# Causal latent attention block followed by a top-two routed expert feed-forward

A Trainium2 kernel in raw Bass, and a series of changes to it. Each change is traced through the code, then its result is given.

The kernel runs one program per engine, and named semaphores order the five programs over three phases. In the attention phase `in_fours` peels the first eight and the last items and runs the others four to a `Fori` trip; the tensor engine makes scores in the two `SC` banks, transposes each head's probabilities through the single bank `PT`, and reads the copies from the four-slot ring `probsT`, which the scalar and vector engines fill. Every two items form a pair that the vector engine routes with the 30 operations of `ROUTE`, and the Pool engine then scatters the pair's rows into per-expert queues in `queue_d`, counted on `queued`. The second phase takes blocks of 256 queue rows through the chosen expert and scatters the results to `y_d`. The last phase weights the two expert outputs, adds them to `x12`, normalises the sum and stores `out`.

## The inputs

The reference program's inputs, by name, type and shape:

~~~text
L0_attn_x: float32 [32, 256, 128]
L0_attn_wq: float32 [128, 1024]
L0_attn_wk_down: float32 [128, 64]
L0_attn_wv_down: float32 [128, 64]
L0_attn_wk_up: float32 [32, 128]
L0_attn_wv_up: float32 [32, 128]
L0_attn_wo: float32 [1024, 128]
L0_ffn_g1: float32 [128]
L0_ffn_be1: float32 [128]
L0_ffn_mix_w: float32 [128, 128]
L0_ffn_mix_b: float32 [128]
L0_ffn_g2: float32 [128]
L0_ffn_be2: float32 [128]
L0_ffn_router_w: float32 [128, 8]
L0_ffn_w1: float32 [8, 128, 512]
L0_ffn_b1: float32 [8, 512]
L0_ffn_w2: float32 [8, 512, 128]
L0_ffn_b2: float32 [8, 128]
~~~

## The kernel

This version passes the check below. Parts that the changes do not touch are left out, as marked.

~~~python
from contextlib import ExitStack
import concourse.bass as bass
from concourse import mybir
F32 = mybir.dt.float32
I32 = mybir.dt.int32
U32 = mybir.dt.uint32
F32R = mybir.dt.float32r
BF16 = mybir.dt.bfloat16
ALU = mybir.AluOpType
ACT = mybir.ActivationFunctionType
AX = mybir.AxisListType
P = 128
EPS = 1e-5
MASKED = -1e30
NOWHERE = 1e6
HEADS = 8
GROUPS = 2
REP = HEADS // GROUPS
LAT = 32
EXPERTS = 8
BLOCK = 2 * P
ROW = 132
ACT_HEADS = (0, 2, 4, 6)
PROJECT_SLOTS = (0, 2, 3, 4, 5, 6, 7)
class Item:
    def __init__(self, group, off, count, size=4):
        self.group, self.off, self.count, self.size = group, off, count, size
        self.parity, self.slot = off % 2, off % 4
    def shift(self, d):
        return Item(self.group, self.off + d, self.count, self.size)
    def pair_shift(self, d):
        return Item(self.group, self.off // 2 + d, self.count // 2, self.size // 2)
    def exists(self):
        return not isinstance(self.group, int) or 0 <= self.size * self.group + self.off < self.count
    def n(self, per, k=0):
        return self.group * (self.size * per) + (self.off * per + k) if per else k
    def uses(self, per=16, ring=2):
        return self.group * (self.size // ring * per) + (self.off // ring + 1) * per
def wait(eng, sem, value):
    if not isinstance(value, int) or value > 0:
        eng.wait_ge(sem, value)
def wait_apart(eng, sem, value, apart):
    if not isinstance(value, int) or value > 0:
        eng.wait_ge(sem, value)
        eng.sem_inc(apart)
def in_fours(eng, count, step, before=1, after=1, first=1):
    for i in range(-before, 4 * first):
        step(Item(0, i, count))
    with eng.Fori(first, count // 4 - 1) as j:
        for off in range(4):
            step(Item(j, off, count))
    for i in range(count - 4, count + after):
        step(Item(0, i, count))
def build(nc, x, wq, wk_down, wv_down, wk_up, wv_up, wo, g1, be1, mix_w, mix_b, g2, be2, router_w, w1, b1, w2, b2, out):
    NB, T, D = x.shape
    F = w1.shape[2]
    FT = F // P
    QT = T // P
    assert D == P and QT == 2 and NB % 4 == 0 and FT == 4
    TILES = NB * QT
    SCALE = float(P) ** -0.5
    HB = HEADS
    x_t = x.rearrange("b (t p) d -> b p t d", p=P)
    out_t = out.rearrange("b (t p) d -> b p t d", p=P)
    TOKENS = NB * T
    REGION = TOKENS + BLOCK
    BLOCKS = 2 * TOKENS // BLOCK + EXPERTS
    SPARE = EXPERTS * REGION
    assert BLOCKS % 4 == 0
    queue_d = nc.dram_tensor("queue_scratch", [SPARE + EXPERTS * BLOCK, ROW], F32).ap()
    y_d = nc.dram_tensor("y_scratch", [2 * TOKENS, D], F32).ap()
    y_t = y_d.rearrange("(k b t p) d -> b p k t d", k=2, b=NB, p=P)
    with ExitStack() as ctx:
        stay, attention = ctx.enter_context(ExitStack()), ExitStack()
        def sb(name, shape, dt=F32, part=None):
            return (part or stay).enter_context(nc.sbuf_tensor(name, shape, dt))
        def sem(name):
            return ctx.enter_context(nc.semaphore(name))
        bank = [ctx.enter_context(nc.psum_tensor(f"bank{i}", [P, 512], F32)) for i in range(8)]
        SC, PT, YL, PA, PC = bank[0:2], bank[2], bank[3], bank[4:6], bank[6:8]
# ... lines 81 to 139 left out
        rr1 = sb("rr1", [P, QT], part=attention)
        x1 = sb("x1", [P, QT, D], part=attention)
        x1c = sb("x1c", [P, QT, D], part=attention)
        x1T = sb("x1T", [P, T], part=attention)
        x2 = sb("x2", [P, QT, D], part=attention)
        st2 = sb("st2", [P, QT, 6], part=attention)
        mv2 = sb("mv2", [P, QT, 2], part=attention)
        ve2 = sb("ve2", [P, QT], part=attention)
        r2 = sb("r2", [P, QT], part=attention)
        z2_all = sb("z2_all", [P, TILES, D], part=attention)
        z2 = sb("z2", [P, QT, D], part=attention)
        z2T = sb("z2T", [P, T], part=attention)
        logits = sb("logits", [P, 2, QT, EXPERTS], part=attention)
        RT = 2 * QT
        small = [P, RT, EXPERTS]
        shifted = sb("shifted", small, part=attention)
        expd = sb("expd", small, part=attention)
        gate = sb("gate", small, part=attention)
        equal = sb("equal", small, part=attention)
# ... lines 159 to 165 left out
        rank0 = sb("rank0", [P, RT], part=attention)
        rank1 = sb("rank1", [P, RT], part=attention)
        ranks = sb("ranks", [P, 2, RT, EXPERTS], part=attention)
        counts = sb("counts", [P, EXPERTS, RT], part=attention)
        totals = sb("totals", [P, EXPERTS, RT], part=attention)
        keep = sb("keep", [P, EXPERTS, RT], part=attention)
        base = sb("base", [P, EXPERTS], part=attention)
        place = sb("place", small, part=attention)
        picked = sb("picked", small, part=attention)
        slots = sb("slots", [P, 2, RT], U32, part=attention)
        first_expert = sb("first_expert", [P, RT], part=attention)
        stage = sb("stage", [P, RT, ROW], part=attention)
        steps_of = sb("steps_of", [P, TOKENS // BLOCK], part=attention)
        block_no = sb("block_no", [P, BLOCKS], part=attention)
        region = sb("region", [P, EXPERTS], part=attention)
        amount = sb("amount", [P, EXPERTS], part=attention)
        filled = sb("filled", [P, EXPERTS, TOKENS // BLOCK], part=attention)
        n_blocks = sb("n_blocks", [P, EXPERTS], part=attention)
        ones8 = sb("ones8", [P, EXPERTS], part=attention)
        ends = sb("ends", [P, EXPERTS], part=attention)
        past = sb("past", [P, BLOCKS, EXPERTS], part=attention)
# ... lines 187 to 202 left out
        st3 = sb("st3", [P, QT, 6])
        mv3 = sb("mv3", [P, 2, QT, 2])
        ve3 = sb("ve3", [P, QT])
        r3 = sb("r3", [P, 2, QT])
        mr3 = sb("mr3", [P, QT])
        nb3 = sb("nb3", [P, 2, QT])
        o_sb = sb("o_sb", [P, 2, QT, D])
        names = ("w_in0 w_in1 w_in2 w_in3 w_in4 const_ready set_pe set_act set_dve xq_in0 xq_in1 xr_in0 xr_in1 "
                 "s1_pe s1_act s1_dve sc_done max_done exp_done pt_done pt_act pt_dve pv_done "
                 "a_pe a_act a_dve a_pool b_pe b_act b_dve b_pool r_pe r_act r_dve r_pool queued pads_sent "
                 "plan_dve apart_pool apart_pe apart_dve apart_sp xb_in0 xb_in1 xb_in2 xb_in3 t_done zt_done w1_moved up_done silu_done "
                 "down_done y_read dest_done y_sent0 y_sent1 y_sent2 y_sent3 yv_in0 yv_in1 fin_dve fin_pool fin_act o_out0 o_out1").split()
        S = {n: sem(n) for n in names}
        xq_in = [S["xq_in0"], S["xq_in1"]]
        xr_in = [S["xr_in0"], S["xr_in1"]]
        xb_in = [S[f"xb_in{i}"] for i in range(4)]
        y_sent = [S[f"y_sent{i}"] for i in range(4)]
        yv_in = [S["yv_in0"], S["yv_in1"]]
        o_out = [S["o_out0"], S["o_out1"]]
        w_in = [S[f"w_in{i}"] for i in range(5)]
        const_ready, set_pe, set_act, set_dve = (S[n] for n in "const_ready set_pe set_act set_dve".split())
        s1_pe, s1_act, s1_dve = S["s1_pe"], S["s1_act"], S["s1_dve"]
        sc_done, max_done, exp_done, pt_done, pv_done = (S[n] for n in "sc_done max_done exp_done pt_done pv_done".split())
        pt_act, pt_dve = S["pt_act"], S["pt_dve"]
        a_pe, a_act, a_dve, a_pool = (S[n] for n in "a_pe a_act a_dve a_pool".split())
        b_pe, b_act, b_dve, b_pool = (S[n] for n in "b_pe b_act b_dve b_pool".split())
        r_pe, r_act, r_dve, r_pool = (S[n] for n in "r_pe r_act r_dve r_pool".split())
        queued, pads_sent, plan_dve = S["queued"], S["pads_sent"], S["plan_dve"]
        t_done, zt_done, w1_moved, up_done = (S[n] for n in "t_done zt_done w1_moved up_done".split())
        silu_done, down_done, y_read, dest_done = (S[n] for n in "silu_done down_done y_read dest_done".split())
        fin_dve, fin_pool, fin_act = (S[n] for n in "fin_dve fin_pool fin_act".split())
        NA = len(ACT_HEADS)
        ND = HEADS - NA
        S1 = 7
        A_PE, A_ACT, A_DVE, A_POOL = 3, 2, 7, 9
        B_PE, B_ACT, B_DVE, B_POOL = 3, 2, 9, 4
        R_DVE, R_POOL = 30, 3
        PLAN = 15
        SET_DVE = 17
        CONSTS = 19
        LAG = dict(after=6, first=2)
        def copied(eng, b, h):
            if h in ACT_HEADS:
                wait(eng, pt_act, b.n(NA, sum(k <= h for k in ACT_HEADS)))
            else:
                wait(eng, pt_dve, b.n(ND, sum(k <= h and k not in ACT_HEADS for k in range(HEADS))))
        def lag(b, h, d):
            return b.shift((h - d) // HEADS), (h - d) % HEADS
        block = ctx.enter_context(nc.Block())
        @block.sync
        def _(sp):
# ... lines 254 to 268 left out
            def step(i):
                c, p = i.shift(1), i.shift(1).parity
                if c.exists():
                    wait(sp, s1_pe, c.n(S1, 1 - 2 * S1))
                    sp.dma_start(xq[:, p], x_t[dyn(c)]).then_inc(xq_in[p], 16)
                c, p = i, i.parity
                if c.exists():
                    wait(sp, a_dve, c.n(A_DVE, 3 - 2 * A_DVE))
                    sp.dma_start(xr[:, p], x_t[dyn(c)]).then_inc(xr_in[p], 16)
            def dyn(c):
                return c.n(1)
            sp.wait_ge(const_ready, CONSTS)
            for n in range(EXPERTS):
                sp.dma_start(queue_d[SPARE + n * BLOCK:SPARE + (n + 1) * BLOCK, :].rearrange("(m p) d -> p m d", p=P),
                             pad_rows[:]).then_inc(pads_sent, 16)
            in_fours(sp, NB, step, **LAG)
            sp.wait_ge(plan_dve, 1)
            for e in range(EXPERTS):
                end = sp.value_load(pads_i[0:1, e:e + 1], min_val=0, max_val=SPARE - BLOCK)
                sp.dma_start(queue_d[bass.ds(end, BLOCK), :].rearrange("(m p) d -> p m d", p=P),
                             pad_rows[:]).then_inc(pads_sent, 16)
            sp.wait_ge(pads_sent, 2 * EXPERTS * 16)
            sp.wait_ge(queued, 16 * 2 * TILES)
            sp.wait_ge(plan_dve, PLAN)
            def step(i):
                c, p = i, i.slot
                if c.exists():
                    row = sp.value_load(rows_i[0:1, bass.ds(c.n(1), 1)], min_val=0, max_val=SPARE + (EXPERTS - 1) * BLOCK)
                    wait_apart(sp, t_done, c.n(1, -3), S["apart_sp"])
                    wait_apart(sp, dest_done, c.n(2, -6), S["apart_sp"])
                    sp.dma_start(xb[:, p], queue_d[bass.ds(row, BLOCK), :].rearrange("(m p) d -> p m d", p=P)
                                 ).then_inc(xb_in[p], 16)
# ... lines 301 to 303 left out
            def step(i):
                c, p = i.shift(2), i.shift(2).parity
                if c.exists():
                    wait(sp, fin_dve, c.n(8, 4 - 16))
                    for k in range(2):
                        sp.dma_start(yv[:, p, k], y_t[dyn(c)][:, k]).then_inc(yv_in[p], 16)
                c, p = i.shift(-1), i.shift(-1).parity
                if c.exists():
                    wait(sp, fin_act, c.n(2, 2))
                    sp.dma_start(out_t[dyn(c)], o_sb[:, p]).then_inc(o_out[p], 16)
            in_fours(sp, NB, step, before=2, after=1)
            for p in range(2):
                sp.wait_ge(o_out[p], 16 * NB // 2)
        @block.gpsimd
        def _(pool):
            def const(ins):
                ins.then_inc(const_ready, 1)
            def ramp(t, pattern, start=0, by_row=0):
                const(pool.iota(t, pattern=pattern, base=start, channel_multiplier=by_row,
                                allow_small_or_imprecise_dtypes=True))
# ... lines 324 to 326 left out
            ramp(iota_down[:], [[-1, EXPERTS]], start=EXPERTS)
            const(pool.memset(earlier[:], 1.0))
            const(pool.memset(ones_bf[:], 1.0))
            const(pool.memset(pad_rows[:], 0.0))
            const(pool.memset(keep[:], 1.0))
            const(pool.memset(ones8[:], 1.0))
            ramp(region[:], [[REGION, EXPERTS]])
            ramp(steps_of[:], [[BLOCK, TOKENS // BLOCK]])
            ramp(block_no[:], [[1, BLOCKS]])
            const(pool.memset(stage[:], 0.0))
            pool.wait_ge(const_ready, 13)
            const(pool.affine_select(out=ident[:], in_=ident[:], compare_op=ALU.not_equal, fill=1.0,
                                     base=0, pattern=[[-1, P]], channel_multiplier=1))
            const(pool.affine_select(out=mask_bf[:], in_=mask_bf[:], compare_op=ALU.is_ge, fill=MASKED,
                                     base=0, pattern=[[-1, P]], channel_multiplier=1))
            const(pool.affine_select(out=earlier[:], in_=earlier[:], compare_op=ALU.is_ge, fill=0.0,
                                     base=-1, pattern=[[1, P]], channel_multiplier=-1))
            const(pool.memset(pad_rows[:, :, D:D + 1], NOWHERE))
            ramp(stage[:, :, D], [[P, RT]], start=-RT * P, by_row=1)
            pool.wait_ge(const_ready, 18)
            pool.tensor_copy(ident_bf[:], ident[:]).then_inc(const_ready, 1)
            def wait(eng, sem, value):
                wait_apart(eng, sem, value, S["apart_pool"])
            def fetch(q):
                if not q.exists():
                    return
                wait(pool, queued, q.n(16 * 2 * RT))
                wait(pool, r_dve, q.n(R_DVE, R_DVE))
                pool.tensor_copy(stage[:, :, 0:D], z2_all[:, bass.ds(q.n(RT), RT), :]).then_inc(r_pool, 1)
                pool.tensor_scalar(stage[:, :, D], stage[:, :, D], float(RT * P), None, ALU.add,
                                   ALU.bypass).then_inc(r_pool, 1)
                pool.tensor_copy(stage[:, :, D + 1], first_expert[:]).then_inc(r_pool, 1)
                wait(pool, r_pool, q.n(R_POOL, R_POOL))
            def enqueue(q, which):
                if not q.exists():
                    return
                for n in which:
                    k, t = divmod(n, RT)
                    pool.indirect_dma_start(
                        out=queue_d, out_offset=bass.IndirectOffsetOnAxis(ap=slots[:, k, t:t + 1], axis=0),
                        in_=stage[:, t, :], in_offset=None, bounds_check=SPARE - 1, oob_is_err=False,
                    ).then_inc(queued, 16)
            def step(i):
                even = i.parity == 0
                q = i.pair_shift(-3)
                if even:
                    fetch(q)
                c = i.shift(-2)
                if c.exists():
                    wait(pool, b_dve, c.n(B_DVE, 6))
                    pool.tensor_scalar(ve2[:], mv2[:, :, 1], EPS, None, ALU.add, ALU.bypass).then_inc(b_pool, 1)
                    wait(pool, b_pool, c.n(B_POOL, 1))
                    pool.tensor_tensor(r2[:], ve2[:], half_neg[:], ALU.pow).then_inc(b_pool, 1)
                    pool.tensor_tensor(x12[:, bass.ds(c.n(QT), QT), :], x1[:], x2[:], ALU.add).then_inc(b_pool, 1)
                    wait(pool, b_dve, c.n(B_DVE, 8))
                    pool.tensor_copy(z2_all[:, bass.ds(c.n(QT), QT), :], z2[:]).then_inc(b_pool, 1)
                enqueue(q, range(0, 3) if even else range(6, 8))
                c = i.shift(-1)
                if c.exists():
                    wait(pool, a_dve, c.n(A_DVE, 7))
                    pool.tensor_scalar(ve1[:], mv1[:, :, 1], EPS, None, ALU.add, ALU.bypass).then_inc(a_pool, 1)
                    wait(pool, a_pool, c.n(A_POOL, 1))
                    pool.tensor_tensor(r1[:], ve1[:], half_neg[:], ALU.pow).then_inc(a_pool, 1)
                    wait(pool, b_pool, c.n(B_POOL))
                    pool.tensor_tensor(x1[:], a_sb[:], mv1[:, :, 0].unsqueeze(2).broadcast_to([P, QT, D]),
                                       ALU.subtract).then_inc(a_pool, 1)
                    wait(pool, a_pool, c.n(A_POOL, 3))
                    pool.tensor_tensor(x1[:], x1[:], r1[:].unsqueeze(2).broadcast_to([P, QT, D]),
                                       ALU.mult).then_inc(a_pool, 1)
                    wait(pool, a_pool, c.n(A_POOL, 4))
                    pool.tensor_tensor(x1c[:], x1[:], c1[:].unsqueeze(1).broadcast_to([P, QT, D]),
                                       ALU.add).then_inc(a_pool, 1)
                    pool.tensor_tensor(u1[:, 0], mv1[:, :, 1], r1[:], ALU.mult).then_inc(a_pool, 1)
                    wait(pool, a_pool, c.n(A_POOL, 6))
                    pool.tensor_tensor(u1[:, 1], u1[:, 0], r1[:], ALU.mult).then_inc(a_pool, 1)
                    wait(pool, a_pool, c.n(A_POOL, 7))
                    pool.tensor_scalar(u1[:, 2], u1[:, 1], EPS, None, ALU.add, ALU.bypass).then_inc(a_pool, 1)
                    wait(pool, a_pool, c.n(A_POOL, 8))
                    pool.tensor_tensor(rr1[:], u1[:, 2], half_neg[:], ALU.pow).then_inc(a_pool, 1)
                if even:
                    enqueue(q, range(3, 6))
            in_fours(pool, NB, step, **LAG)
            def step(i):
                c, p = i, i.slot
                if c.exists():
                    wait(pool, y_read, c.n(1, 1))
                    wait(pool, dest_done, c.n(2, 2))
                    for m in range(2):
                        pool.indirect_dma_start(
                            out=y_d, out_offset=bass.IndirectOffsetOnAxis(ap=dest[:, p, m:m + 1], axis=0),
                            in_=yb[:, p, m, :], in_offset=None, bounds_check=2 * TOKENS - 1, oob_is_err=False,
                        ).then_inc(y_sent[p], 16)
            in_fours(pool, BLOCKS, step, before=0, after=0)
            def step(i):
                c, p = i, i.parity
                if c.exists():
                    wait(pool, fin_dve, c.n(8, 8))
                    wait(pool, fin_act, c.n(2, -2))
                    pool.tensor_scalar(ve3[:], mv3[:, p, :, 1], EPS, None, ALU.add, ALU.bypass).then_inc(fin_pool, 1)
                    wait(pool, fin_pool, c.n(4, 1))
                    pool.tensor_tensor(r3[:, p], ve3[:], half_neg[:], ALU.pow).then_inc(fin_pool, 1)
                    wait(pool, fin_pool, c.n(4, 2))
                    pool.tensor_tensor(mr3[:], mv3[:, p, :, 0], r3[:, p], ALU.mult).then_inc(fin_pool, 1)
                    wait(pool, fin_pool, c.n(4, 3))
                    pool.tensor_scalar(nb3[:, p], mr3[:], -1.0, None, ALU.mult, ALU.bypass).then_inc(fin_pool, 1)
            in_fours(pool, NB, step, before=0, after=0)
        @block.tensor
        def _(pe):
# ... lines 435 to 481 left out
            def transpose_probs(b, h):
                wait(pe, exp_done, b.n(HB, h + 1))
                copied(pe, *lag(b, h, 1))
                for n in range(3):
                    ins = tr(PT[:, n * P:(n + 1) * P], probs[:, h % 4, n * P:(n + 1) * P], ident[:])
                ins.then_inc(pt_done, 1)
            def values(b, h):
# ... lines 489 to 491 left out
                if h == 0:
                    wait(pe, s1_dve, b.n(S1, 7))
                    wait(pe, a_dve, b.n(A_DVE, 2 - A_DVE))
                o = YL[LAT * r:LAT * (r + 1), :]
                pt = probsT[:, h % 4, :]
# ... lines 497 to 500 left out
            def s1(c, slot):
# ... lines 502 to 506 left out
                if k == 0:
                    wait(pe, xq_in[p], c.uses())
                    for t in range(QT):
                        ins = tr(pa[:, t * P:(t + 1) * P], xq[:, p, t], ident[:])
# ... lines 511 to 528 left out
            def after(b, slot):
                c = b.shift(-1)
                if c.exists() and slot == 1:
                    wait(pe, a_act, c.n(A_ACT, 1))
                    wait(pe, b_act, c.n(B_ACT, 1 - B_ACT))
                    for g in range(GROUPS):
                        for t in range(QT):
                            ins = tr(PC[0][:, (g * QT + t) * P:(g * QT + t + 1) * P],
                                     recb[:, t, g * REP:(g + 1) * REP].rearrange("p h l -> p (h l)"), ident[:])
                    ins.then_inc(a_pe, 1)
                if c.exists() and slot == 4:
                    wait(pe, a_dve, c.n(A_DVE, 2))
                    for t in range(QT):
                        for g in range(GROUPS):
                            ins = mm(PC[0][:, t * P:(t + 1) * P], ylT[:, g, t * P:(t + 1) * P], wvo[:, g, :],
                                     start=g == 0, stop=g == GROUPS - 1)
                    ins.then_inc(a_pe, 1)
                if c.exists() and slot == 7:
                    wait(pe, a_pool, c.n(A_POOL, 4))
                    for t in range(QT):
                        ins = tr(PC[0][:, t * P:(t + 1) * P], x1[:, t], ident[:])
                    ins.then_inc(a_pe, 1)
                c = b.shift(-2)
                if c.exists() and slot == 1:
                    wait(pe, b_dve, c.n(B_DVE))
                    wait(pe, b_act, c.n(B_ACT, 1))
                    for t in range(QT):
                        ins = mm(PC[1][:, t * P:(t + 1) * P], x1T[:, t * P:(t + 1) * P], m1[:], start=True, stop=True)
                    ins.then_inc(b_pe, 1)
                q = b.pair_shift(-2)
                if q.exists() and b.parity == 1 and slot == 3:
                    wait(pe, r_dve, q.n(R_DVE, 17))
                    wait(pe, b_dve, b.shift(-2).n(B_DVE, 2) if b.shift(-2).exists() else 0)
                    hot = both_hot[:].rearrange("p t e -> p (t e)")
                    n = RT * EXPERTS
                    mm(PC[1][:, 0:n], earlier[:], hot, start=True, stop=True)
                    mm(PC[1][:, n:2 * n], ones_bf[:], hot, start=True, stop=True).then_inc(r_pe, 1)
                if c.exists() and slot == 4:
                    wait(pe, b_dve, c.n(B_DVE, 8))
                    q = b.pair_shift(-2)
                    wait(pe, r_dve, (q.n(R_DVE, 18) if b.parity == 1 else q.n(R_DVE, 18 - R_DVE)) if q.exists() or
                         b.parity == 0 else 0)
                    for t in range(QT):
                        ins = tr(PC[1][:, t * P:(t + 1) * P], z2[:, t], ident[:])
                    ins.then_inc(b_pe, 1)
                if c.exists() and slot == 6:
                    wait(pe, b_act, c.n(B_ACT, 2))
                    for t in range(QT):
                        ins = mm(PC[1][:, t * EXPERTS:(t + 1) * EXPERTS], z2T[:, t * P:(t + 1) * P], rg[:],
                                 start=True, stop=True)
                    ins.then_inc(b_pe, 1)
            def step(b):
                for h in range(HEADS):
                    bb, hh = lag(b, h, -1)
                    if bb.exists():
                        scores(bb, hh)
                    bb, hh = lag(b, h, 4)
                    if bb.exists():
                        values(bb, hh)
                    s1(b.shift(1), h)
                    after(b, h)
                    bb, hh = lag(b, h, 2)
                    if bb.exists():
                        transpose_probs(bb, hh)
# ... lines 593 to 595 left out
            def expert_of(eng, c):
                return eng.value_load(experts_i[0:1, bass.ds(c.n(1), 1)], min_val=0, max_val=EXPERTS - 1)
            def rows_to_columns(c):
                p = c.parity
                wait(pe, xb_in[c.slot], c.uses(ring=4))
                wait(pe, zt_done, c.n(1, -1))
                for m in range(2):
                    ins = tr(bank[6 + p][:, m * P:(m + 1) * P], xb[:, c.slot, m, 0:D], ident[:])
                ins.then_inc(t_done, 1)
# ... lines 605 to 626 left out
            def step(i):
                if i.shift(1).exists():
                    rows_to_columns(i.shift(1))
                if i.exists():
                    up(i)
                if i.shift(-1).exists():
                    down(i.shift(-1))
            in_fours(pe, BLOCKS, step, before=1, after=1)
        @block.scalar
        def _(act):
# ... lines 637 to 645 left out
            def exps(b, h):
                p, bk = b.parity, SC[h % 2]
                wait(act, max_done, b.n(HB, h + 1))
                wait(act, pt_done, b.n(HB, h - 3))
                for t in range(QT):
                    ins = nc.scalar.activation(probs[:, h % 4, t * P:(t + 1 + t) * P], bk[:, t * T:t * T + (t + 1) * P],
                                               ACT.Exp, bias=negm[:, p, t, h:h + 1], accum_out=sums[:, p, t, h:h + 1])
                ins.then_inc(exp_done, 1)
            def copy_probs(b, h):
                if h in ACT_HEADS:
                    wait(act, pt_done, b.n(HB, h + 1))
                    wait(act, pv_done, b.n(HB, h - 3))
                    cp(probsT[:, h % 4, :], PT[:, 0:3 * P]).then_inc(pt_act, 1)
# ... lines 659 to 674 left out
            def after(b, slot):
# ... lines 676 to 687 left out
                if c.exists() and slot == 5:
                    wait(act, b_pe, c.n(B_PE, 2))
                    cp(z2T[:], PC[1][:, 0:T]).then_inc(b_act, 1)
                q = b.pair_shift(-2)
                if q.exists() and b.parity == 0 and slot == 2:
                    wait(act, r_dve, q.n(R_DVE, 2))
                    nc.scalar.activation(expd[:], shifted[:], ACT.Exp).then_inc(r_act, 1)
            def step(b):
                for h in range(HEADS):
                    bb, hh = lag(b, h, 3)
                    if bb.exists():
                        copy_probs(bb, hh)
                    bb, hh = lag(b, h, 1)
                    s1(bb.shift(1), hh)
                    if b.exists():
                        exps(b, h)
                    after(b, h)
            in_fours(act, NB, step, **LAG)
            def step(i):
                c, p = i.shift(1), i.shift(1).parity
                if c.exists():
                    wait(act, t_done, c.n(1, 1))
                    wait(act, up_done, c.n(2, -2))
                    cp(zT[:, p], bank[6 + p][:, 0:BLOCK]).then_inc(zt_done, 1)
                c, p = i, i.parity
                if c.exists():
                    for f in range(FT):
                        if f % 2 == 0:
                            wait(act, up_done, c.n(2, f // 2 + 1))
                        if f == 0:
                            wait(act, down_done, c.n(1, -1))
                        nc.scalar.activation(hT[:, p, f, :],
                                             bank[2 * p + f // 2][:, (f % 2) * BLOCK:(f % 2 + 1) * BLOCK],
                                             ACT.Silu, bias=w1_cur[:, p, F + f:F + f + 1]).then_inc(silu_done, 1)
            in_fours(act, BLOCKS, step, before=1, after=0)
            def step(i):
                c, p = i, i.parity
                if c.exists():
                    wait(act, fin_pool, c.n(4, 4))
                    wait(act, o_out[p], c.uses() - 16)
                    for t in range(QT):
                        nc.scalar.activation(o_sb[:, p, t], acc[:, p, t], ACT.Identity, bias=nb3[:, p, t:t + 1],
                                             scale=r3[:, p, t:t + 1]).then_inc(fin_act, 1)
            in_fours(act, NB, step, before=0, after=0)
        @block.vector
        def _(dve):
            v = nc.vector
            links = [0]
            def link(ins):
                links[0] += 1
                ins.then_inc(set_dve, 1)
                dve.wait_ge(set_dve, links[0])
# ... lines 740 to 767 left out
            def maxes(b, h):
                p, bk = b.parity, SC[h % 2]
                wait(dve, sc_done, b.n(HB, h + 1))
                for t in range(QT):
                    ins = v.tensor_reduce(negm[:, p, t, h:h + 1], bk[:, t * T:t * T + (t + 1) * P], axis=AX.X,
                                          op=ALU.max, negate=True)
                ins.then_inc(max_done, 1)
            def copy_probs(b, h):
                if h not in ACT_HEADS:
                    wait(dve, pt_done, b.n(HB, h + 1))
                    wait(dve, pv_done, b.n(HB, h - 3))
                    v.tensor_copy(probsT[:, h % 4, :], PT[:, 0:3 * P]).then_inc(pt_dve, 1)
# ... lines 780 to 800 left out
            def latents(b, slot):
                c = b.shift(-1)
                if c.exists() and slot == 3:
                    wait(dve, a_act, c.n(A_ACT, 2))
                    wait(dve, pv_done, c.n(HB, HEADS))
                    v.tensor_tensor(ylT[:].rearrange("p g t -> p (g t)"), YL[:, :],
                                    rs_sb[:].rearrange("p g t -> p (g t)"), ALU.mult).then_inc(a_dve, 1)
            def stats(src, st, mv, done, value, between=lambda: None):
                between()
                wait(dve, done, value(0))
                for t in range(QT):
                    v.bn_stats(st[:, t], src[:, t]).then_inc(done, 1)
                between()
                wait_apart(dve, done, value(2), S["apart_dve"])
                for t in range(QT):
                    v.bn_aggr(mv[:, t], st[:, t]).then_inc(done, 1)
            def after(b, slot, between):
                c = b.shift(-1)
                if c.exists() and slot == 0:
                    wait(dve, exp_done, c.n(HB, HEADS))
                    v.reciprocal(recips[:], sums[:, c.parity]).then_inc(a_dve, 1)
                if c.exists() and slot == 5:
                    wait(dve, a_pe, c.n(A_PE, 2))
                    wait(dve, xr_in[c.parity], c.uses())
                    v.tensor_tensor(a_sb[:], PC[0][:, 0:T].rearrange("p (t d) -> p t d", t=QT), xr[:, c.parity],
                                    ALU.add).then_inc(a_dve, 1)
                    stats(a_sb, st1, mv1, a_dve, lambda k: c.n(A_DVE, 3 + k), between)
                c = b.shift(-2)
                if c.exists() and slot == 2:
                    wait(dve, b_pe, c.n(B_PE, 1))
                    wait(dve, a_pool, c.n(A_POOL, 9))
                    wait(dve, b_pool, c.n(B_POOL))
                    for t in range(QT):
                        v.scalar_tensor_tensor(x2[:, t], PC[1][:, t * P:(t + 1) * P], rr1[:, t:t + 1], x1c[:, t],
                                               ALU.mult, ALU.add).then_inc(b_dve, 1)
                    stats(x2, st2, mv2, b_dve, lambda k: c.n(B_DVE, 2 + k), between)
                if c.exists() and slot == 3:
                    wait(dve, b_pool, c.n(B_POOL, 2))
                    for t in range(QT):
                        v.tensor_scalar(z2[:, t], x2[:, t], mv2[:, t, 0:1], r2[:, t:t + 1],
                                        ALU.subtract, ALU.mult).then_inc(b_dve, 1)
                if c.exists() and slot == 7:
                    wait(dve, b_pe, c.n(B_PE, 3))
                    v.tensor_tensor(logits[:, c.parity],
                                    PC[1][:, 0:QT * EXPERTS].rearrange("p (t e) -> p t e", t=QT),
                                    rb[:].unsqueeze(1).broadcast_to([P, QT, EXPERTS]), ALU.add).then_inc(b_dve, 1)
            down8 = iota_down[:].unsqueeze(1).broadcast_to(small)
            def over(t):
                return t.unsqueeze(2).broadcast_to(small)
            def by_expert(t):
                return t.rearrange("p t e -> p e t")
            pair_logits = logits[:].rearrange("p b t e -> p (b t) e")
            ROUTE = [
# ... lines 854 to 871 left out
                lambda q: v.tensor_copy(counts[:], by_expert(ranks[:, 1])),
                lambda q: v.tensor_tensor(counts[:, :, 0], counts[:, :, 0], base[:], ALU.add),
                lambda q: v.tensor_tensor_scan(totals[:].rearrange("p e t -> p (e t)"),
                                               keep[:].rearrange("p e t -> p (e t)"),
                                               counts[:].rearrange("p e t -> p (e t)"), 0.0, ALU.mult, ALU.add),
                lambda q: v.tensor_tensor(place[:], ranks[:, 0], totals[:].rearrange("p e t -> p t e"), ALU.add),
                lambda q: v.tensor_tensor(place[:], place[:], ranks[:, 1], ALU.subtract),
                lambda q: v.tensor_copy(base[:], totals[:, :, RT - 1]),
                lambda q: v.tensor_tensor(picked[:], first_hot[:], place[:], ALU.mult),
                lambda q: v.tensor_reduce(slots[:, 0], picked[:], axis=AX.X, op=ALU.add),
                lambda q: v.tensor_tensor(picked[:], second_hot[:], place[:], ALU.mult),
                lambda q: v.tensor_reduce(slots[:, 1], picked[:], axis=AX.X, op=ALU.add),
                lambda q: v.tensor_scalar(first_expert[:], rank0[:], -1.0, float(EXPERTS), ALU.mult, ALU.add),
                lambda q: v.tensor_copy(weights[:, :, bass.ds(q.n(RT), RT)], top_w[:]),
            ]
            assert len(ROUTE) == R_DVE
            BY_SLOT = (1, 2, 2, 4, 6, 8, 10, 12, 14, 16, 17, 17, 21, 24, 27, 30)
            def route(b, k):
                q = b.pair_shift(-2)
                if not q.exists():
                    return
                wait(dve, r_dve, q.n(R_DVE, k))
                if k == 0:
                    wait(dve, b_dve, b.shift(-4 - b.parity).shift(1).n(B_DVE, B_DVE))
                if k == 2:
                    wait(dve, r_act, q.n(1, 1))
                if k == 17:
                    wait(dve, r_pe, q.n(1, 1))
                if k == 25:
                    wait(dve, queued, q.n(16 * 2 * RT))
                with nc.allow_low_precision(reason="rows of the queues are whole numbers below 2 ** 24"):
                    ROUTE[k](q).then_inc(r_dve, 1)
            def step(b):
                for h in range(HEADS):
                    at = b.parity * HEADS + h
                    left = list(range(BY_SLOT[at - 1] if at else 0, BY_SLOT[at]))
                    def between():
                        if left:
                            route(b, left.pop(0))
                    latents(b, h)
                    bb, hh = lag(b, h, 3)
                    if bb.exists():
                        copy_probs(bb, hh)
                    if len(left) > 3:
                        between()
                    bb, hh = lag(b, h, -1)
                    if bb.exists():
                        maxes(bb, hh)
                    between()
                    bb, hh = lag(b, h, 1)
                    s1(bb.shift(1), hh)
                    between()
                    after(b, h, between)
                    while left:
                        between()
            in_fours(dve, NB, step, **LAG)
            planned = [0]
            def plan(ins):
                planned[0] += 1
                ins.then_inc(plan_dve, 1)
                dve.wait_ge(plan_dve, planned[0])
            dve.wait_ge(r_dve, R_DVE * NB // 2)
            plan(v.tensor_copy(pads_i[:], base[0:1, :]))
            plan(v.scalar_tensor_tensor(amount[:], region[:], -1.0, base[:], ALU.mult, ALU.add))
# ... lines 936 to 954 left out
            def expert_of(c):
                return dve.value_load(experts_i[0:1, bass.ds(c.n(1), 1)], min_val=0, max_val=EXPERTS - 1)
            def step(i):
                c, p = i.shift(1), i.shift(1).parity
                if c.exists():
                    e = expert_of(c)
                    wait(dve, up_done, c.n(2, -2))
                    wait(dve, silu_done, c.n(FT, -FT))
                    v.tensor_copy(w1_cur[:, p], w1_sb[:, bass.ds(e, 1), :].rearrange("p e f -> p (e f)")
                                  ).then_inc(w1_moved, 1)
                c, p = i, i.slot
                if c.exists():
                    wait(dve, xb_in[p], c.uses(ring=4))
                    wait(dve, dest_done, c.n(2))
                    v.tensor_scalar(other[:], xb[:, p, :, D + 1], block_expert[:, bass.ds(c.n(1), 1)], float(TOKENS),
                                    ALU.not_equal, ALU.mult).then_inc(dest_done, 1)
                    wait(dve, dest_done, c.n(2, 1))
                    wait(dve, y_sent[p], c.uses(32, ring=4) - 32)
                    v.tensor_tensor(dest[:, p], other[:], xb[:, p, :, D], ALU.add).then_inc(dest_done, 1)
                c, p = i.shift(-1), i.shift(-1).parity
                if c.exists():
                    e = expert_of(c)
                    wait(dve, down_done, c.n(1, 1))
                    wait(dve, y_sent[c.slot], c.uses(32, ring=4) - 32)
                    v.tensor_tensor(yb[:, c.slot],
                                    bank[4 + p][:, 0:2 * D].rearrange("p (m d) -> p m d", m=2),
                                    b2_bc[:, bass.ds(e, 1), :].broadcast_to([P, 2, D]),
                                    ALU.add).then_inc(y_read, 1)
            in_fours(dve, BLOCKS, step, before=1, after=1)
            def step(i):
                c, p = i, i.parity
                if not c.exists():
                    return
                wait(dve, yv_in[p], c.uses(32))
                wait(dve, fin_act, c.n(2, -2))
                for t in range(QT):
                    tile = bass.ds(c.n(QT, t), 1)
                    v.scalar_tensor_tensor(acc1[:, t], yv[:, p, 0, t], weights[:, 0, tile],
                                           x12[:, tile, :].rearrange("p a d -> p (a d)"),
                                           ALU.mult, ALU.add).then_inc(fin_dve, 1)
                wait(dve, fin_dve, c.n(8, 2))
                for t in range(QT):
                    tile = bass.ds(c.n(QT, t), 1)
                    v.scalar_tensor_tensor(acc[:, p, t], yv[:, p, 1, t], weights[:, 1, tile], acc1[:, t],
                                           ALU.mult, ALU.add).then_inc(fin_dve, 1)
                stats(acc[:, p], st3, mv3[:, p], fin_dve, lambda k: c.n(8, 4 + k))
            in_fours(dve, NB, step, before=0, after=0)
_INS = ['L0_attn_x', 'L0_attn_wq', 'L0_attn_wk_down', 'L0_attn_wv_down', 'L0_attn_wk_up', 'L0_attn_wv_up', 'L0_attn_wo',
        'L0_ffn_g1', 'L0_ffn_be1', 'L0_ffn_mix_w', 'L0_ffn_mix_b', 'L0_ffn_g2', 'L0_ffn_be2', 'L0_ffn_router_w',
        'L0_ffn_w1', 'L0_ffn_b1', 'L0_ffn_w2', 'L0_ffn_b2']
def kernel(**inputs):
# ... lines 1006 to 1010 left out
    for name in _INS:
        a = np.ascontiguousarray(inputs[name])
        arrays[f"in_{name}"] = a
        args.append(nc.dram_tensor(f"in_{name}", a.shape, mybir.dt.from_np(a.dtype), kind="ExternalInput").ap())
    shape = inputs["L0_attn_x"].shape
    args.append(nc.dram_tensor("out_0", shape, F32, kind="ExternalOutput").ap())
# ... lines 1017 to 1020 left out
~~~

## The check

Each version is built for the chip and then run in the instruction-level simulator with its race detector on. The run must end, and the outputs must be finite and agree with the reference within bounds. A version can fail by a data race (a PSUM bank conflict among them), a semaphore race, a deadlock, NaN or inf, wrong values, a read of memory that it has not written, or a refusal by the build. The simulator fills memory that was never written with NaN and refuses most reads of bytes that still belong to an earlier tile.

## Change 1, to the kernel above

~~~diff
--- before.py
+++ after.py
@@ -20,7 +20,7 @@
 EXPERTS = 8
 BLOCK = 2 * P
 ROW = 132
-ACT_HEADS = (0, 2, 4, 6)
+ACT_HEADS = (0, 2, 4, 5, 6)
 PROJECT_SLOTS = (0, 2, 3, 4, 5, 6, 7)
 class Item:
     def __init__(self, group, off, count, size=4):
@@ -146,7 +146,7 @@
         mv2 = sb("mv2", [P, QT, 2], part=attention)
         ve2 = sb("ve2", [P, QT], part=attention)
         r2 = sb("r2", [P, QT], part=attention)
-        z2_all = sb("z2_all", [P, TILES, D], part=attention)
+        rows_all = sb("rows_all", [P, TILES, ROW], part=attention)
         z2 = sb("z2", [P, QT, D], part=attention)
         z2T = sb("z2T", [P, T], part=attention)
         logits = sb("logits", [P, 2, QT, EXPERTS], part=attention)
@@ -172,9 +172,8 @@
         base = sb("base", [P, EXPERTS], part=attention)
         place = sb("place", small, part=attention)
         picked = sb("picked", small, part=attention)
-        slots = sb("slots", [P, 2, RT], U32, part=attention)
-        first_expert = sb("first_expert", [P, RT], part=attention)
-        stage = sb("stage", [P, RT, ROW], part=attention)
+        slots = sb("slots", [P, 2, 2, RT], U32, part=attention)
+        stage = sb("stage", [P, 2, RT, ROW], part=attention)
         steps_of = sb("steps_of", [P, TOKENS // BLOCK], part=attention)
         block_no = sb("block_no", [P, BLOCKS], part=attention)
         region = sb("region", [P, EXPERTS], part=attention)
@@ -236,7 +235,7 @@
         S1 = 7
         A_PE, A_ACT, A_DVE, A_POOL = 3, 2, 7, 9
         B_PE, B_ACT, B_DVE, B_POOL = 3, 2, 9, 4
-        R_DVE, R_POOL = 30, 3
+        R_DVE = 30
         PLAN = 15
         SET_DVE = 17
         CONSTS = 19
@@ -333,7 +332,7 @@
             ramp(region[:], [[REGION, EXPERTS]])
             ramp(steps_of[:], [[BLOCK, TOKENS // BLOCK]])
             ramp(block_no[:], [[1, BLOCKS]])
-            const(pool.memset(stage[:], 0.0))
+            const(pool.memset(rows_all[:, :, D:], 0.0))
             pool.wait_ge(const_ready, 13)
             const(pool.affine_select(out=ident[:], in_=ident[:], compare_op=ALU.not_equal, fill=1.0,
                                      base=0, pattern=[[-1, P]], channel_multiplier=1))
@@ -342,7 +341,7 @@
             const(pool.affine_select(out=earlier[:], in_=earlier[:], compare_op=ALU.is_ge, fill=0.0,
                                      base=-1, pattern=[[1, P]], channel_multiplier=-1))
             const(pool.memset(pad_rows[:, :, D:D + 1], NOWHERE))
-            ramp(stage[:, :, D], [[P, RT]], start=-RT * P, by_row=1)
+            ramp(rows_all[:, :, D], [[P, TILES]], by_row=1)
             pool.wait_ge(const_ready, 18)
             pool.tensor_copy(ident_bf[:], ident[:]).then_inc(const_ready, 1)
             def wait(eng, sem, value):
@@ -350,21 +349,23 @@
             def fetch(q):
                 if not q.exists():
                     return
-                wait(pool, queued, q.n(16 * 2 * RT))
                 wait(pool, r_dve, q.n(R_DVE, R_DVE))
-                pool.tensor_copy(stage[:, :, 0:D], z2_all[:, bass.ds(q.n(RT), RT), :]).then_inc(r_pool, 1)
-                pool.tensor_scalar(stage[:, :, D], stage[:, :, D], float(RT * P), None, ALU.add,
-                                   ALU.bypass).then_inc(r_pool, 1)
-                pool.tensor_copy(stage[:, :, D + 1], first_expert[:]).then_inc(r_pool, 1)
-                wait(pool, r_pool, q.n(R_POOL, R_POOL))
+                wait(pool, b_pool, q.n(2 * B_POOL, 2 * B_POOL))
+                if isinstance(q.group, int):
+                    pool.sem_inc(r_pool)
+                    return
+                wait(pool, queued, q.n(16 * 2 * RT, -16 * 2 * RT))
+                pool.tensor_copy(stage[:, q.parity], rows_all[:, bass.ds(q.n(RT), RT), :]).then_inc(r_pool, 1)
+                wait(pool, r_pool, q.n(1, 1))
             def enqueue(q, which):
                 if not q.exists():
                     return
                 for n in which:
                     k, t = divmod(n, RT)
+                    row = rows_all[:, q.n(RT, t), :] if isinstance(q.group, int) else stage[:, q.parity, t, :]
                     pool.indirect_dma_start(
-                        out=queue_d, out_offset=bass.IndirectOffsetOnAxis(ap=slots[:, k, t:t + 1], axis=0),
-                        in_=stage[:, t, :], in_offset=None, bounds_check=SPARE - 1, oob_is_err=False,
+                        out=queue_d, out_offset=bass.IndirectOffsetOnAxis(ap=slots[:, q.parity, k, t:t + 1], axis=0),
+                        in_=row, in_offset=None, bounds_check=SPARE - 1, oob_is_err=False,
                     ).then_inc(queued, 16)
             def step(i):
                 even = i.parity == 0
@@ -379,7 +380,7 @@
                     pool.tensor_tensor(r2[:], ve2[:], half_neg[:], ALU.pow).then_inc(b_pool, 1)
                     pool.tensor_tensor(x12[:, bass.ds(c.n(QT), QT), :], x1[:], x2[:], ALU.add).then_inc(b_pool, 1)
                     wait(pool, b_dve, c.n(B_DVE, 8))
-                    pool.tensor_copy(z2_all[:, bass.ds(c.n(QT), QT), :], z2[:]).then_inc(b_pool, 1)
+                    pool.tensor_copy(rows_all[:, bass.ds(c.n(QT), QT), 0:D], z2[:]).then_inc(b_pool, 1)
                 enqueue(q, range(0, 3) if even else range(6, 8))
                 c = i.shift(-1)
                 if c.exists():
@@ -878,10 +879,10 @@
                 lambda q: v.tensor_tensor(place[:], place[:], ranks[:, 1], ALU.subtract),
                 lambda q: v.tensor_copy(base[:], totals[:, :, RT - 1]),
                 lambda q: v.tensor_tensor(picked[:], first_hot[:], place[:], ALU.mult),
-                lambda q: v.tensor_reduce(slots[:, 0], picked[:], axis=AX.X, op=ALU.add),
+                lambda q: v.tensor_reduce(slots[:, q.parity, 0], picked[:], axis=AX.X, op=ALU.add),
                 lambda q: v.tensor_tensor(picked[:], second_hot[:], place[:], ALU.mult),
-                lambda q: v.tensor_reduce(slots[:, 1], picked[:], axis=AX.X, op=ALU.add),
-                lambda q: v.tensor_scalar(first_expert[:], rank0[:], -1.0, float(EXPERTS), ALU.mult, ALU.add),
+                lambda q: v.tensor_reduce(slots[:, q.parity, 1], picked[:], axis=AX.X, op=ALU.add),
+                lambda q: v.tensor_scalar(rows_all[:, bass.ds(q.n(RT), RT), D + 1], rank0[:], -1.0, float(EXPERTS), ALU.mult, ALU.add),
                 lambda q: v.tensor_copy(weights[:, :, bass.ds(q.n(RT), RT)], top_w[:]),
             ]
             assert len(ROUTE) == R_DVE
@@ -898,7 +899,7 @@
                 if k == 17:
                     wait(dve, r_pe, q.n(1, 1))
                 if k == 25:
-                    wait(dve, queued, q.n(16 * 2 * RT))
+                    wait(dve, queued, q.n(16 * 2 * RT, -16 * 2 * RT))
                 with nc.allow_low_precision(reason="rows of the queues are whole numbers below 2 ** 24"):
                     ROUTE[k](q).then_inc(r_dve, 1)
             def step(b):
~~~

The change gives head 5's `probsT` copy to the scalar engine, keeps queue rows in `rows_all`, and double-buffers `stage` and `slots`, with peeled steps scattering straight from `rows_all`. Two things are to be checked: whether the `queued` values awaited in `fetch` and at `k == 25` imply completion of every scatter reading the half to be overwritten, and whether `r_pool` counts agree across peeled and looped steps.

A pair makes eight scatters, each `.then_inc(queued, 16)`, so a pair adds 128. At `k == 25` the vector engine awaits 128(q - 1). For pair 2 that is 128, and the next write is to `slots[:, 0, 0]`, which pair 0's scatters read. Pair 1's scatters need `r_dve` at 60, `b_pool` at 16, `r_pool` at 2 and `queued` at 0, so they can be in flight beside pair 0's, with 256 increments on the way. The Trainium skill's DMA page states that 16 engines post their +1 independently and that a later transfer's increments can fill an earlier one's count. Reaching 128 therefore does not imply that pair 0 is complete. `fetch` awaits the same value for pair 2, but after `r_dve` 90, so the vector wait is met first.

`r_pool` gets one `sem_inc` in a peeled `fetch` and one `then_inc` in a looped one. Pair 0 gives 1; pair 1, first in the loop, gives 2 and awaits `q.n(1, 1)`, which is 2. These counts agree, but the `queued` wait stays ambiguous.

Verdict: it fails with a semaphore race.

Result: the version failed with a semaphore race.

~~~text
SemaphoreRace: DVE (I-8836) waits for semaphore $135 queued >= 128, which can be met by Pool (I-908) (incremented it to 16), Pool (I-911) (incremented it to 32), Pool (I-914) (incremented it to 48), Pool (I-942) (incremented it to 64), Pool (I-945) (incremented it to 80), Pool (I-948) (incremented it to 96), Pool (I-961) (incremented it to 112), Pool (I-964) (incremented it to 128) and also by Pool (I-1064) (incremented it to 144), Pool (I-1067) (incremented it to 160), Pool (I-1070) (incremented it to 176), Pool (I-1114) (incremented it to 192), Pool (I-1117) (incremented it to 208), Pool (I-1120) (incremented it to 224), Pool (I-1149) (incremented it to 240), Pool (I-1152) (incremented it to 256): on hardware the wait may pass after either.
~~~

## Change 2, to the kernel above

~~~diff
--- before.py
+++ after.py
@@ -20,7 +20,7 @@
 EXPERTS = 8
 BLOCK = 2 * P
 ROW = 132
-ACT_HEADS = (0, 2, 4, 6)
+ACT_HEADS = (0, 1, 3, 5, 7)
 PROJECT_SLOTS = (0, 2, 3, 4, 5, 6, 7)
 class Item:
     def __init__(self, group, off, count, size=4):
~~~

The change makes `ACT_HEADS` `(0, 1, 3, 5, 7)`, so the scalar engine copies five heads' transposed probabilities and the vector engine copies heads 2, 4 and 6. Two things are to be checked: whether the `pt_act` and `pt_dve` counts in `copied` match the increments for every head and item, and whether `pv_done` orders successive writes to each `probsT` slot when different engines make them.

`NA` is 5 and `ND` is 3. The scalar engine adds one to `pt_act` for heads 0, 1, 3, 5 and 7 in that order, and `copied` asks 5b + 1 to 5b + 5 for them. The vector engine adds one to `pt_dve` for heads 2, 4 and 6, for which `copied` asks 3b + 1, 3b + 2 and 3b + 3. Before head 0 of item 0, `lag` gives head 7 of item -1, whose count is -5 + 5 = 0, and `wait` skips it. Counts and increments match, so each transpose into `PT` follows the previous head's copy out of it.

Slots go by `h % 4`. Heads 0 and 4 share slot 0 across the engines; slots 1 and 3 stay with the scalar engine and slot 2 with the vector engine. A copy awaits `pv_done` at 8b + h - 3, the count through the head four earlier. The tensor engine awaits head 0's copy in `transpose_probs` at step 3 and runs `values` for head 0 at step 4. Head 4's write awaits 8b + 1, so it follows head 0's write and read. Head 0 of the next item awaits 8b + 5, so it follows head 4's.

Verdict: it passes the check.

Result: the version passed the check.

## Change 3, to the kernel above

~~~diff
--- before.py
+++ after.py
@@ -20,7 +20,7 @@
 EXPERTS = 8
 BLOCK = 2 * P
 ROW = 132
-ACT_HEADS = (0, 2, 4, 6)
+ACT_HEADS = (0, 2, 4, 5, 6)
 PROJECT_SLOTS = (0, 2, 3, 4, 5, 6, 7)
 class Item:
     def __init__(self, group, off, count, size=4):
~~~

The change adds head 5 to `ACT_HEADS`, moving its copy from `PT` to `probsT` from the vector engine to the scalar engine. Two things are to be checked: whether `probsT` slot 1, written for heads 1 and 5 by different engines, is rewritten only after `values` has read it, and whether `copied` awaits the right `pt_act` and `pt_dve` counts with `NA` 5 and `ND` 3.

Heads 1 and 5 both land in `probsT[:, 1, :]`, head 1 from the vector engine and head 5 now from the scalar engine. The tensor engine awaits head 1's copy in `transpose_probs` for head 2, at step 4, and runs `values` for head 1 at step 5. Head 5's copy awaits `pv_done` at 8b + 2, which counts heads 0 and 1 of the item. Head 1 of the next item awaits 8(b + 1) - 2 = 8b + 6, which counts through head 5. For item 0 the value for head 1 is -2 and `wait` skips it; the slot holds nothing yet. Each rewrite of slot 1 follows the read before it.

With `NA` 5, `copied` asks `pt_act` for 5b + 1 to 5b + 5 at heads 0, 2, 4, 5 and 6, the order in which `copy_probs` adds one. With `ND` 3 it asks `pt_dve` for 3b + 1, 3b + 2 and 3b + 3 at heads 1, 3 and 7. A `Fori` trip advances the counts by 20 and 12, four items' worth. `PT` is overwritten only after its copy.

Verdict: it passes the check.

Result: the version passed the check.

## Change 4, on top of change 3

~~~diff
--- before.py
+++ after.py
@@ -20,7 +20,7 @@
 EXPERTS = 8
 BLOCK = 2 * P
 ROW = 132
-ACT_HEADS = (0, 2, 4, 5, 6)
+ACT_HEADS = (1, 3, 5, 7)
 PROJECT_SLOTS = (0, 2, 3, 4, 5, 6, 7)
 class Item:
     def __init__(self, group, off, count, size=4):
~~~

The change sets `ACT_HEADS` to `(1, 3, 5, 7)`, so the scalar engine copies the odd heads into `probsT` and the vector engine the even ones. Two things are to be checked: whether the program order of `copy_probs`, `maxes` and `exps` leaves no cycle of waits with `transpose_probs`, and whether `copied` names the correct semaphore and count when `lag` reaches back to the previous item's head 7.

Let g = 8b + h count heads across items. At step g the scalar engine copies head g - 3 if odd, then runs `exps` for g; the vector engine copies it if even, then runs `maxes` for g + 1; the tensor engine ends with `transpose_probs` for g - 2. That transpose awaits `exps` of step g - 2 and the copy of g - 3. The copy awaits the transpose of step g - 1 and `values` of step g - 3. `exps` awaits `maxes` of step g - 1 and the transpose of step g - 2. Of these waits, only the transpose's on the copy stays inside one step, and the copy precedes `exps` and `maxes` there. `maxes` awaits the `scores` that the tensor engine issues first in that step. `latents`, ahead of the vector copy at slot 3, awaits `values` of the previous head 7, which precedes that step's transpose. These waits close no cycle.

`lag(b, 0, 1)` gives item b - 1, head 7. It is in `ACT_HEADS`, so `copied` asks `pt_act` for 4(b - 1) + 4 = 4b, exactly four scalar copies for each earlier item. For item 0 the value is 0 and is skipped.

Verdict: it passes the check.

Result: the version passed the check.
